# Two-layer recurrent network: gated delta-rule attention with routed expert gating

A Trainium2 kernel in Tile, and a series of changes to it. Each change is traced through the code, then its result is given.

The first layer leaves its results in the DRAM tensors `x2` and `xTp`, and `Attn` then works through 16 groups of tokens, four head pairs to a group. `run` keeps a heap of generator steps keyed by time: `PLAN` gives each stage a slot (48 time units) and a start, and every `yield` re-queues the stage later, so the heap order is the code order of the instructions. TensorE fills the PSUM pools `pj`, `lv`, `ep`, `gp` and `st`, ScalarE does activations and copies, VectorE and GpSimd do elementwise work, and SP issues the loads and stores. Tile derives the semaphores from the code order and hands out the slots of each tag at first writes. `tab` adds order edges between activations that need function tables.

## The inputs

The reference program's inputs, by name, type and shape:

~~~text
L0_attn_x: float32 [8, 1024, 128]
L0_attn_time_mix_k: float32 [1, 1, 128]
L0_attn_time_mix_v: float32 [1, 1, 128]
L0_attn_time_mix_r: float32 [1, 1, 128]
L0_attn_time_decay: float32 [16, 8]
L0_attn_time_first: float32 [16, 8]
L0_attn_Wk: float32 [128, 128]
L0_attn_Wv: float32 [128, 128]
L0_attn_Wr: float32 [128, 128]
L0_attn_Wo: float32 [128, 128]
L0_attn_ln_g: float32 [128]
L0_attn_ln_b: float32 [128]
L0_ffn_w_gate: float32 [352, 128]
L0_ffn_w_up: float32 [352, 128]
L0_ffn_w_down: float32 [128, 352]
L1_attn_Wq: float32 [1024, 128]
L1_attn_Wk: float32 [1024, 128]
L1_attn_Wv: float32 [1024, 128]
L1_attn_wq_conv: float32 [1024, 1, 4]
L1_attn_wk_conv: float32 [1024, 1, 4]
L1_attn_wv_conv: float32 [1024, 1, 4]
L1_attn_Wfa: float32 [128, 128]
L1_attn_Wfb: float32 [1024, 128]
L1_attn_Wb: float32 [8, 128]
L1_attn_Wga: float32 [128, 128]
L1_attn_Wgb: float32 [1024, 128]
L1_attn_A_log: float32 [8]
L1_attn_dt_bias: float32 [8, 128]
L1_attn_o_norm_w: float32 [128]
L1_attn_Wo: float32 [128, 1024]
L1_ffn_W1: float32 [4, 128, 512]
L1_ffn_b1: float32 [4, 512]
L1_ffn_W2: float32 [4, 512, 128]
L1_ffn_b2: float32 [4, 128]
L1_ffn_Wg: float32 [128, 4]
L1_ffn_bg: float32 [4]
~~~

## The kernel

This version passes the check below. Parts that the changes do not touch are left out, as marked.

~~~python
import heapq
from contextlib import ExitStack
import concourse.bass as bass
import concourse.tile as tile
from concourse import mybir
from concourse._compat import with_exitstack
F32 = mybir.dt.float32
I32 = mybir.dt.int32
AF = mybir.ActivationFunctionType
ALU = mybir.AluOpType
AX = mybir.AxisListType
PSUM = bass.MemoryType.PSUM
DRAM = bass.MemoryType.DRAM
P = 128
NBP = 4
NC4 = 4
H = 8
LN_EPS = 1e-5
FI = 352
FCH = ((0, 128), (128, 128), (256, 96))
class K:
    def __init__(self, tc):
        self.tc = tc
        self.nc = tc.nc
    def t(self, pool, shape, tag, dt=F32):
        return pool.tile(shape, dt, name=tag, tag=tag)
def make_ident(nc, ident):
    nc.gpsimd.memset(ident, 0.0)
    nc.gpsimd.affine_select(out=ident, in_=ident, pattern=[[-1, P]], compare_op=ALU.not_equal,
                            fill=1.0, base=0, channel_multiplier=1)
def rsqrt(k, pool, v, n, tag):
    nc = k.nc
    y = k.t(pool, [P, n], tag + "_y")
    t = k.t(pool, [P, n], tag + "_nt")
    nc.vector.tensor_scalar(out=y.bitcast(I32), in0=v.bitcast(I32), scalar1=1, scalar2=None, op0=ALU.logical_shift_right)
    nc.vector.tensor_scalar(out=y.bitcast(I32), in0=y.bitcast(I32), scalar1=-1, scalar2=0x5F3759DF, op0=ALU.mult, op1=ALU.add)
    for _ in range(3):
        nc.gpsimd.tensor_tensor(out=t, in0=y, in1=y, op=ALU.mult)
        nc.gpsimd.tensor_tensor(out=t, in0=t, in1=v, op=ALU.mult)
        nc.gpsimd.tensor_scalar(out=t, in0=t, scalar1=-0.5, scalar2=1.5, op0=ALU.mult, op1=ALU.add)
        nc.gpsimd.tensor_tensor(out=y, in0=y, in1=t, op=ALU.mult)
    return y
def quant(k, pool, src, dst, n, tag, rows=P):
    nc = k.nc
    v3 = lambda a: a.rearrange("p (n k) -> p n k", k=16)
# ... lines 46 to 61 left out
def load_weights(k, I, cst, c0, tmp, ps):
# ... lines 63 to 65 left out
    ld = nc.sync.dma_start
    def w(name, shape, src=None, eng=None, pool=None):
        a = k.t(pool or cst, shape, name)
        (eng or nc.sync).dma_start(out=a, in_=src if src is not None else I[name])
        return a
# ... lines 71 to 130 left out
def value_weights(k, I, D, pool):
    nc = k.nc
    for i in range(4):
        wv = k.t(pool, [P, 256], "wv0")
        nc.sync.dma_start(out=wv, in_=I["wqkvT"][:, 2, 256 * i:256 * i + 256])
        cv = k.t(pool, [P, 4, 256], "cv0")
        nc.sync.dma_start(out=cv, in_=I["convv"][:, :, 256 * i:256 * i + 256].to_broadcast([P, 4, 256]))
        nc.vector.tensor_tensor(out=cv, in0=cv, in1=wv.unsqueeze(1).to_broadcast([P, 4, 256]), op=ALU.mult)
        nc.sync.dma_start(out=D["wv"][i], in_=cv)
def layer0(k, I, D, ctx):
    tc, nc = k.tc, k.nc
    wk = ctx.enter_context(tc.tile_pool(name="p1", bufs=2))
    st1 = ctx.enter_context(tc.tile_pool(name="p1s", bufs=2))
    ps = ctx.enter_context(tc.tile_pool(name="ps1", bufs=8, space=PSUM))
# ... lines 145 to 148 left out
    G = lambda: k.t(ps, [P, 512], "g")
    for bp in range(NBP):
        prev = None
        for c in range(NC4):
# ... lines 153 to 229 left out
            gg = k.t(wk, [P, 512], "g0")
            nc.scalar.activation(out=gg, in_=pd, func=AF.Silu)
            sv = s.rearrange("p j c -> p (j c)")
            nc.vector.tensor_mul(gg, gg, sv)
            x2 = k.t(wk, [P, 4, P], "x2")
            nc.vector.tensor_tensor(out=x2.rearrange("p j c -> p (j c)"), in0=gg,
                                    in1=xg.rearrange("p j c -> p (j c)"), op=ALU.add)
            nc.sync.dma_start(out=D["x2"][g], in_=x2)
            xn2 = layernorm(k, st1, wk, x2, "ln2")
            pt = G()
            for j in range(4):
                nc.tensor.transpose(pt[:, P * j:P * j + P], xn2[:, j, :], k.ident)
            xp = k.t(wk, [P, 2, 256], "xp1")
            nc.scalar.copy(xp.rearrange("p b t -> p (b t)"), pt)
            nc.sync.dma_start(out=D["xTp"][:, 2 * bp:2 * bp + 2, 3 + 256 * c:3 + 256 * c + 256], in_=xp)
def stats(k, pool, srcs, tag):
    nc = k.nc
    n = len(srcs)
    st = k.t(pool, [P, n, 6], tag + "_st")
    mv = k.t(pool, [P, n, 2], tag + "_mv")
    for j, s in enumerate(srcs):
        nc.vector.bn_stats(out=st[:, j, :], in_=s)
        nc.vector.bn_aggr(out=mv[:, j, :], in_=st[:, j, :])
    return mv
def layernorm(k, pool, wk, x, tag):
    nc = k.nc
    mv = stats(k, pool, [x[:, j, :] for j in range(4)], tag)
    v = k.t(pool, [P, 4], tag + "_v")
    nc.vector.tensor_scalar(out=v, in0=mv[:, :, 1], scalar1=LN_EPS, scalar2=None, op0=ALU.add)
    rs = rsqrt(k, pool, v, 4, tag)
    xn = k.t(wk, [P, 4, P], tag + "_xn")
    for j in range(4):
        nc.vector.tensor_scalar(out=xn[:, j, :], in0=x[:, j, :], scalar1=mv[:, j, 0:1], scalar2=rs[:, j:j + 1],
                                op0=ALU.subtract, op1=ALU.mult)
    return xn
def view(a, off, dims):
    return bass.AP(tensor=a.tensor, offset=a.offset + off, ap=[a.ap[0], *dims])
SLOT = 48
PACE = {}
PLAN = (
    (-8, 14, "prep", 0), (-7, 4.5, "beta", 0),
    (-8, 30, "rates", None), (-7, 8, "softplus", None), (-6, 6.8, "decays", None),
    (-7, 4, "conv", None), (-6, 0, "silu", None), (-6, 2.5, "stats", None), (-6, 8.5, "levels", None),
    (-6, 35, "ship", None), (-6, 37, "solve", 3),
    (-1, 25, "merge", None), (-1, 28, "keys", None),
    (-1, 34, "values", None), (0, 2.5, "values_act", None),
    (-1, 42, "gates", None), (0, 4.5, "gates_act", None),
    (0, 3, "state", None), (0, 23, "output", None),
    (0, 4, "route", 0), (0, 13, "expert", None), (1, 2.3, "combine", 3),
)
class Attn:
    def __init__(self, k, I, D, out, ctx):
        self.k, self.I, self.D, self.out = k, I, D, out
        tc, nc = k.tc, k.nc
        E = ctx.enter_context
        pool = lambda name, bufs, **kw: E(tc.tile_pool(name=name, bufs=bufs, **kw))
        self.sb = pool("sb", 1)
        self.pj = pool("pj", 1, space=PSUM)
        self.lv = pool("lv", 1, space=PSUM)
        self.ep = pool("ep", 1, space=PSUM)
        self.gp = pool("gp", 2, space=PSUM)
        self.st = pool("st", 2, space=PSUM)
        self.dr = pool("dr2", 2, space=DRAM)
        self.S = [self.t([P, H, P], "S%d" % b) for b in range(2)]
        self.vf = self.t([P, 8, P], "vf")
        self.af = self.t([P, 8, P], "af")
        self.diag = self.t([P, 32], "diag")
        nc.vector.tensor_reduce(out=self.diag, in_=k.ident.rearrange("p (q t) -> p t q", t=32), axis=AX.X, op=ALU.add)
        self.vt = self.t([P, 8, 64], "vt")
        self.vb = self.t([P, 1024], "vb")
        self.U = self.t([P, 1024], "U")
        for a in (self.vf, self.af, self.vt, self.vb, self.U):
            nc.gpsimd.memset(a, 0.0)
        nc.gpsimd.memset(self.vb[:, 0:1024:33], 1.0)
        self.last = None
    def t(self, shape, tag, bufs=1):
        return self.sb.tile(shape, F32, name=tag, tag=tag, bufs=bufs)
    def G(self):
        return self.k.t(self.gp, [P, 512], "g")
    def E(self):
        return self.k.t(self.ep, [P, 512], "e")
    def Q(self):
        return self.k.t(self.st, [P, 512], "q")
    def tab(self, inst):
        if self.last is not None:
            self.k.tc.add_manual_dep(inst.ins, self.last.name,
                                     mybir.DependencyInfo(mybir.DependencyClass.NoSync, mybir.DependencyReason.DATA),
                                     reason="table order")
        self.last = inst.ins
    def run(self, batches):
        n = 4 * len(batches)
        Bs = {}
        queue = []
        for p in range(n):
            for slot, at, f, which in PLAN:
                if which is None or which == p % 4:
                    queue.append(((p + slot) * SLOT + at, len(queue), f, p, PACE.get(f, 1)))
        heapq.heapify(queue)
        while queue:
            at, m, f, p, pace = heapq.heappop(queue)
            if isinstance(f, str):
                if p // 4 not in Bs:
                    Bs[p // 4] = {"g": batches[p // 4], "pairs": [{} for _ in range(4)]}
                f = getattr(self, f)(Bs[p // 4], p % 4)
                if f is None:
                    continue
            dt = next(f, None)
            if dt is not None:
                heapq.heappush(queue, (at + dt * pace, m, f, p, pace))
    def prep(self, B, i):
        k, nc = self.k, self.k.nc
        bp, c = B["g"] // 4, B["g"] % 4
        xp = B["xp"] = self.t([P, 2, 260], "xp", 3)
        nc.sync.dma_start(out=xp, in_=self.D["xTp"][:, 2 * bp:2 * bp + 2, 256 * c:256 * c + 260])
        yield 4
        fa = B["fa"] = self.t([P, 512], "fa")
        pf = self.E()
        nc.tensor.matmul(pf.rearrange("p (b t) -> p b t", b=2), lhsT=k.wfa, rhs=xp[:, :, 4:260], start=True, stop=True)
        nc.scalar.copy(fa, pf)
        yield 2
        pb = self.E()
        for j in range(4):
            nc.tensor.matmul(pb[:, 8 * j:8 * j + 8], lhsT=self.tok(xp, j), rhs=k.wb, start=True, stop=True)
        be = B["beta"] = self.t([P, 4, H], "beta", 3)
        nc.scalar.copy(be.rearrange("p j h -> p (j h)"), pb[:, :32])
        B["ssq"] = self.t([P, 4, 8], "ssq", 4)
        dt = lambda shape, tag: self.k.t(self.dr, shape, tag)
        B["dM"] = dt([4, 8, 4, 32, 162], "dM")
        B["dB"] = dt([4, P, 8, 96], "dB")
        B["dK"] = dt([4, P, 8, P], "dK")
    def beta(self, B, i):
        be = B["beta"].rearrange("p j h -> p (j h)")
        self.tab(self.k.nc.scalar.activation(out=be, in_=be, func=AF.Sigmoid))
    @staticmethod
    def tok(xp, j, shift=0):
        o = 3 - shift + P * (j % 2)
        return xp[:, j // 2, o:o + P]
    def conv(self, B, i):
        k, nc = self.k, self.k.nc
        V = nc.vector
        r = B["pairs"][i]
        w2 = self.t([P, 2, 256], "wqk")
        nc.sync.dma_start(out=w2, in_=self.I["wqkvT"][:, 0:2, 256 * i:256 * i + 256])
        yield 4
        r["y"] = []
        for hl in range(2):
            for n in range(2):
                q = 1 - n
                pp = k.t(self.pj, [P, 2, 512], "pj")
                for b in range(2):
                    nc.tensor.matmul(pp[:, b, :259], lhsT=w2[:, q, P * hl:P * hl + P], rhs=B["xp"][:, b, 0:259], start=True, stop=True)
                yt = self.t([P, 512], "y", 6)
                y = yt.rearrange("p (b t) -> p b t", b=2)
                w = k.cw[:, q, 2 * i + hl, :]
                nc.scalar.activation(out=y, in_=pp[:, :, 3:259], func=AF.Copy, scale=w[:, 3:4])
                for j in range(3):
                    V.scalar_tensor_tensor(out=y, in0=pp[:, :, j:j + 256], scalar=w[:, j:j + 1], in1=y, op0=ALU.mult, op1=ALU.add)
                r["y"].append(yt)
                yield 8
    def silu(self, B, i):
        r = B["pairs"][i]
        F = r["F"] = self.t([P, 2, 2, 512], "F", 7)
        for hl in range(2):
            for n in range(2):
                self.tab(self.k.nc.scalar.activation(out=F[:, n, hl, :], in_=r["y"][2 * hl + n], func=AF.Silu))
                yield .6
    def stats(self, B, i):
        k, nc = self.k, self.k.nc
        V = nc.vector
        r = B["pairs"][i]
        F = r["F"]
        wd = r["wd"] = self.t([P, 2, 8], "wd", 2)
        pp = k.t(self.pj, [P, 2, 512], "pj")
        Fm = F.rearrange("p i h t -> p i (h t)")
        for n in range(2):
            for u in range(8):
                for qd in range(4):
                    cs = slice(P * u + 32 * qd, P * u + 32 * qd + 32)
                    rows = slice(32 * qd, 32 * qd + 32)
                    if n == 0:
                        nc.tensor.matmul(pp[rows, 0, 64 * u:64 * u + 64].rearrange("p (i t) -> p i t", i=2), lhsT=Fm[:, 0, cs],
                                         rhs=Fm[:, :, cs], start=True, stop=True, tile_position=(0, 32 * qd))
                    else:
                        nc.tensor.matmul(pp[rows, 1, 32 * u:32 * u + 32], lhsT=Fm[:, 1, cs], rhs=Fm[:, 1, cs],
                                         start=True, stop=True, tile_position=(0, 32 * qd))
        dg = self.t([P, 24, 32], "dg")
        V.tensor_tensor(out=dg, in0=pp.rearrange("p a b -> p (a b)")[:, 0:768].rearrange("p (n t) -> p n t", t=32),
                        in1=self.diag.unsqueeze(1).to_broadcast([P, 24, 32]), op=ALU.mult)
        gs = self.t([P, 24], "gs", 2)
        V.tensor_reduce(out=gs, in_=dg, axis=AX.X, op=ALU.add)
        yield 2
        v = self.t([P, 8], "kv_v", 2)
        V.tensor_scalar(out=v, in0=gs[:, 0:16:2], scalar1=128e-6, scalar2=None, op0=ALU.add)
        nc.gpsimd.tensor_copy(wd[:, 1], gs[:, 1:16:2])
        nc.gpsimd.tensor_copy(B["ssq"][:, i], gs[:, 16:24])
        rv = self.t([P, 8], "kv_r", 2)
        V.reciprocal(rv, v)
        V.tensor_tensor(out=wd[:, 0].rearrange("p (h j) -> p h j", h=2), in0=rv.rearrange("p (h j) -> p h j", h=2),
                        in1=B["beta"][:, :, 2 * i:2 * i + 2].rearrange("p j h -> p h j"), op=ALU.mult)
        y = rsqrt(k, self.sb, v, 8, "kv")
        ik = r["ik"] = self.t([P, 8], "ik", 10)
        nc.gpsimd.tensor_tensor(out=ik, in0=y, in1=v, op=ALU.mult)
    def rates(self, B, i):
        k, nc = self.k, self.k.nc
        r = B["pairs"][i]
        RR = r["sp"] = self.t([P, 1024], "R", 2)
        EE = r["E"] = self.t([P, 1024], "E")
        for hl in range(2):
            h = 2 * i + hl
            cs = slice(512 * hl, 512 * hl + 512)
            pz = self.E()
            nc.tensor.matmul(pz, lhsT=k.wfb[:, P * h:P * h + P], rhs=B["fa"], start=True, stop=True)
            dt = k.dt[:, h:h + 1]
            nc.scalar.activation(out=EE[:, cs], in_=pz, func=AF.Abs, bias=dt)
            nc.scalar.activation(out=RR[:, cs], in_=pz, func=AF.Relu, bias=dt)
            yield 3
    def softplus(self, B, i):
        k, nc = self.k, self.k.nc
        V = nc.vector
        r = B["pairs"][i]
        RR, EE = r["sp"], r["E"]
        self.tab(nc.scalar.activation(out=EE, in_=EE, func=AF.Exp, scale=-1.0))
        yield 1
        for hl in range(2):
            cs = slice(512 * hl, 512 * hl + 512)
            L = self.t([P, 512], "L")
            self.tab(nc.scalar.activation(out=L, in_=EE[:, cs], func=AF.Ln, bias=1.0))
            yield .6
            V.tensor_add(RR[:, cs], RR[:, cs], L)
            L = self.t([P, 512], "L")
            V.tensor_scalar(out=L, in0=EE[:, cs], scalar1=1.0, scalar2=-1.0, op0=ALU.add, op1=ALU.add)
            V.tensor_sub(EE[:, cs], EE[:, cs], L)
            yield .6
        V.tensor_add(RR, RR, EE)
    def decays(self, B, i):
        k, nc = self.k, self.k.nc
        r = B["pairs"][i]
        a = r["a"] = r["sp"]
        for hl in range(2):
            h = 2 * i + hl
            cs = slice(512 * hl, 512 * hl + 512)
            self.tab(nc.scalar.activation(out=a[:, cs], in_=r["sp"][:, cs], func=AF.Exp, scale=k.negA[:, h:h + 1]))
    def levels(self, B, i):
        k, nc = self.k, self.k.nc
        V = nc.vector
        r = B["pairs"][i]
        F, tot = r["F"], r["a"]
        M = self.t([P, 8, 162], "M")
        KB = self.t([P, 1024], "KB")
        A = self.t([P, 8, 96], "A")
        V.tensor_tensor(out=KB, in0=F[:, 0].rearrange("p h t -> p (h t)"), in1=tot, op=ALU.mult)
        Fm = F.rearrange("p i h t -> p i (h t)")
        for l in range(7):
            hh = 1 << l
            if l % 2 == 0:
                la = k.t(self.lv, [P, 512], "lv")
            for u in range(8):
                o = la[:, 256 * (l % 2) + 32 * u:256 * (l % 2) + 32 * u + 32]
                if l < 5:
                    for qd in range(4):
                        cs = slice(P * u + 32 * qd, P * u + 32 * qd + 32)
                        rh = Fm[:, :, cs].rearrange("p i (n s t) -> p i n s t", s=2, t=hh)[:, :, :, 1, :]
                        nc.tensor.matmul(o[32 * qd:32 * qd + 32].rearrange("p (i n t) -> p i n t", i=2, t=hh),
                                         lhsT=KB[:, cs], rhs=rh, start=True, stop=True, tile_position=(0, 32 * qd))
                else:
                    if l == 6:
                        o = la[:, 64 * u:64 * u + 64]
                    for b in range(0, P, 2 * hh):
                        L = slice(P * u + b, P * u + b + hh)
                        R = slice(P * u + b + hh, P * u + b + 2 * hh)
                        nc.tensor.matmul(o[b:b + hh], lhsT=KB[:, L], rhs=Fm[:, 1, R], start=True, stop=True,
                                         tile_position=(0, b))
                        nc.tensor.matmul(o[b + hh:b + 2 * hh], lhsT=Fm[:, 0, R], rhs=KB[:, L], start=True, stop=True,
                                         tile_position=(0, b + hh))
            nb = 512 // hh
            tl, tr = tot[:, 0:2 * nb:2], tot[:, 1:2 * nb:2]
            Fr = Fm.rearrange("p i (n s t) -> p i n s t", s=2, t=hh)[:, :, :, 1, :]
            V.tensor_tensor(out=Fr, in0=Fr, in1=view(tl, 0, [[0, 2], [2, nb], [0, hh]]), op=ALU.mult)
            Kl = KB.rearrange("p (n s t) -> p n s t", s=2, t=hh)[:, :, 0, :]
            V.tensor_tensor(out=Kl, in0=Kl, in1=tr.unsqueeze(2).to_broadcast([P, nb, hh]), op=ALU.mult)
            nt = self.t([P, nb], "tot%d" % l, 10 if l == 6 else 1)
            V.tensor_tensor(out=nt, in0=tl, in1=tr, op=ALU.mult)
            tot = nt
# ... lines 513 to 536 left out
    def ship(self, B, i):
        nc = self.k.nc
        M = B["pairs"][i]["M"]
        nc.scalar.copy(M[:, :, 80:162:81], B["pairs"][i]["wd"].rearrange("p q u -> p u q"))
        for qd in range(4):
            nc.sync.dma_start(out=B["dM"][i, :, qd].rearrange("u s e -> s u e"), in_=M[32 * qd:32 * qd + 32])
    def solve(self, B, i):
        k, nc = self.k, self.k.nc
        V = nc.vector
# ... lines 546 to 578 left out
        Z = self.t([P, 256], "Z")
# ... lines 580 to 611 left out
    def merge(self, B, i):
# ... lines 613 to 615 left out
        AK = self.t([P, 8, 96], "AK")
# ... lines 617 to 620 left out
        for qd in range(4):
            rows = slice(32 * qd, 32 * qd + 32)
            nc.sync.dma_start(out=vf[rows, :, rows], in_=B["dV"][i, :, qd].rearrange("u s t -> s u t"))
            nc.sync.dma_start(out=af[rows, :, rows], in_=B["dA"][i, :, qd].rearrange("u s t -> s u t"))
            if qd < 3:
                cs = slice(32, 64) if qd == 1 else slice(0, 32)
                nc.sync.dma_start(out=vt[rows, :, cs], in_=B["dT"][i, :, qd].rearrange("u s t -> s u t"))
        yield 4
        fs = self.t([P, 8, 64], "fs")[:, :, 0:32]
        pf = self.G()
        for b in (0, 64):
            L, R = slice(b, b + 32), slice(b + 32, b + 64)
            for u in range(8):
                nc.tensor.matmul(pf[L, 32 * u:32 * u + 32], lhsT=AK[R, u, 0:32], rhs=vf[R, u, R], start=True, stop=True,
                                 tile_position=(b + 32, b))
            nc.scalar.mul(fs[L], pf[L, 0:256].rearrange("p (u t) -> p u t", u=8), -1.0)
        yield 2
        for b in (0, 64):
            L, R = slice(b, b + 32), slice(b + 32, b + 64)
            for u in range(8):
                nc.tensor.matmul(pf[L, 256 + 32 * u:288 + 32 * u], lhsT=vt[L, u, 0:32], rhs=fs[L, u, :], start=True, stop=True,
                                 tile_position=(b, b))
            nc.scalar.copy(vf[L, :, R], pf[L, 256:512].rearrange("p (u t) -> p u t", u=8))
        yield 2
        pt = self.G()
        L, R = slice(0, 32), slice(32, 64)
        for u in range(8):
            nc.tensor.matmul(pt[R, 32 * u:32 * u + 32], lhsT=fs[L, u, :], rhs=vt[L, u, 0:32], start=True, stop=True,
                             tile_position=(0, 32))
        nc.scalar.copy(vt[R, :, 0:32], pt[R, 0:256].rearrange("p (u t) -> p u t", u=8))
        yield 2
        L, R = slice(0, 64), slice(64, 128)
        f2 = self.t([P, 8, 64], "fs")
        pf = self.G()
        for u in range(8):
            nc.tensor.matmul(pf[L, 64 * u:64 * u + 64], lhsT=AK[R, u, 32:96], rhs=vf[R, u, R], start=True, stop=True,
                             tile_position=(64, 0))
        nc.scalar.mul(f2[L], pf[L].rearrange("p (u t) -> p u t", u=8), -1.0)
        yield 2
        pf = self.G()
        for u in range(8):
            nc.tensor.matmul(pf[L, 64 * u:64 * u + 64], lhsT=vt[L, u, :], rhs=f2[L, u, :], start=True, stop=True,
                             tile_position=(0, 0))
        nc.scalar.copy(vf[L, :, R], pf[L].rearrange("p (u t) -> p u t", u=8))
    def values(self, B, i):
        k, nc = self.k, self.k.nc
        wv = self.t([P, 4, 256], "wv")
        nc.sync.dma_start(out=wv, in_=self.D["wv"][i])
        yield 4
        vN = B["pairs"][i]["vN"] = self.t([P, 2, 2, 2, P], "vN")
        for c in range(2):
            pv = self.G()
            for b in range(2):
                for j in range(4):
                    nc.tensor.matmul(pv[:, 256 * b:256 * b + 256], lhsT=self.tok(B["xp"], 2 * b + c, 3 - j), rhs=wv[:, j, :],
                                     start=(j == 0), stop=(j == 3))
                yield 2
            nc.scalar.copy(vN[:, c].rearrange("p b h d -> p (b h d)"), pv)
    def values_act(self, B, i):
        r = B["pairs"][i]
        vN = r["vN"].rearrange("p c b h d -> p c (b h d)")
        for c in range(2):
            self.tab(self.k.nc.scalar.activation(out=vN[:, c], in_=vN[:, c], func=AF.Silu))
            yield 1
    def state(self, B, i):
        k, nc = self.k, self.k.nc
        V = nc.vector
        r = B["pairs"][i]
        F, kb, vN, vf, af = r["F"], r["kb"], r["vN"], self.vf, self.af
        if i == 0 and B["g"] % 4 == 0:
            for s in self.S:
                nc.gpsimd.memset(s, 0.0)
        so = r["so"] = self.t([P, 2, 2, 2], "so", 2)
        jk = self.t([P, P], "junk")
        Sm = self.t([P, 512], "Sm")
        Q = [(b, hl, slice(P * (2 * b + hl), P * (2 * b + hl) + P)) for b in range(2) for hl in range(2)]
        for c in range(2):
            cols = lambda q, hl, b: F[:, q, hl, P * (2 * b + c):P * (2 * b + c) + P]
            S0 = [self.S[b][:, 2 * i + hl, :] if c == 0 else Sm[:, cs] for b, hl, cs in Q]
            S1 = [self.S[b][:, 2 * i + hl, :] if c == 1 else Sm[:, cs] for b, hl, cs in Q]
            pr = self.Q()
            for (b, hl, cs), S in zip(Q, S0):
                nc.tensor.matmul(pr[:, cs], lhsT=cols(0, hl, b), rhs=S, start=True, stop=True)
            yield 1.5
            rr = self.t([P, 512], "rr")
            for b, hl, cs in Q:
                u = 4 * hl + 2 * b + c
                V.scalar_tensor_tensor(out=rr[:, cs], in0=vN[:, c, b, hl, :], scalar=r["ik"][:, u:u + 1], in1=pr[:, cs],
                                       op0=ALU.mult, op1=ALU.subtract)
            yield 1.5
            pu = self.Q()
            for b, hl, cs in Q:
                nc.tensor.matmul(pu[:, cs], lhsT=vf[:, 4 * hl + 2 * b + c, :], rhs=rr[:, cs], start=True, stop=True)
            yield 1.5
            u = self.t([P, 512], "u")
            nc.scalar.copy(u, pu)
            yield 1
            pS = self.Q()
            for b, hl, cs in Q:
                nc.tensor.matmul(pS[:, cs], lhsT=kb[:, 4 * hl + 2 * b + c, :], rhs=u[:, cs], start=True, stop=True)
            yield 1.5
            for (b, hl, cs), S, Sn in zip(Q, S0, S1):
                n = 4 * hl + 2 * b + c
                V.scalar_tensor_tensor(out=Sn, in0=S, scalar=r["gam"][:, n:n + 1], in1=pS[:, cs], op0=ALU.mult, op1=ALU.add)
            pq = self.Q()
            for (b, hl, cs), S in zip(Q, S0):
                nc.tensor.matmul(pq[:, cs], lhsT=cols(1, hl, b), rhs=S, start=True, stop=False)
                nc.tensor.matmul(pq[:, cs], lhsT=af[:, 4 * hl + 2 * b + c, :], rhs=u[:, cs], start=False, stop=True)
            yield 2.5
            nc.scalar.copy(vN[:, c].rearrange("p b h d -> p (b h d)"), pq)
            for b, hl, cs in Q:
                nc.scalar.activation(out=jk, in_=vN[:, c, b, hl, :], func=AF.Square, accum_out=so[:, hl, b, c:c + 1])
    def keys(self, B, i):
        kb = B["pairs"][i]["kb"] = self.t([P, 8, P], "kb")
        self.k.nc.sync.dma_start(out=kb, in_=B["dK"][i])
    def gates(self, B, i):
        k, nc = self.k, self.k.nc
        if i == 0:
            ga = B["ga"] = self.t([P, 512], "ga")
            pg = self.G()
            nc.tensor.matmul(pg.rearrange("p (b t) -> p b t", b=2), lhsT=k.wga, rhs=B["xp"][:, :, 3:259], start=True, stop=True)
            nc.scalar.copy(ga, pg)
        yield 2
        wgb = self.t([P, 256], "wgb")
        nc.sync.dma_start(out=wgb, in_=self.I["wgbT"][:, 256 * i:256 * i + 256])
        B["pairs"][i]["sg"] = []
        for c in range(2):
            pg = self.G()
            for b in range(2):
                nc.tensor.matmul(pg[:, 256 * b:256 * b + 256], lhsT=B["ga"][:, P * (2 * b + c):P * (2 * b + c) + P], rhs=wgb,
                                 start=True, stop=True)
            sg = self.t([P, 512], "sg", 2)
            nc.scalar.copy(sg, pg)
            B["pairs"][i]["sg"].append(sg)
            yield 1
    def gates_act(self, B, i):
        r = B["pairs"][i]
        for sg in r["sg"]:
            self.tab(self.k.nc.scalar.activation(out=sg, in_=sg, func=AF.Sigmoid))
            yield .6
    def output(self, B, i):
        k, nc = self.k, self.k.nc
        V = nc.vector
        r = B["pairs"][i]
        o, so = r["vN"], r["so"]
        wo = self.t([P, 2, P], "wo")
        nc.sync.dma_start(out=wo, in_=self.I["wo1T"][:, 2 * i:2 * i + 2, :])
        nc.gpsimd.tensor_scalar(out=wo, in0=wo, scalar1=k.onw[:, 0:1], scalar2=None, op0=ALU.mult)
        v = self.t([P, 8], "ov", 2)
        nc.gpsimd.tensor_scalar(out=v, in0=B["ssq"][:, i], scalar1=128e-5 * P,
                                scalar2=16384e-11 * P, op0=ALU.mult, op1=ALU.add)
        nc.gpsimd.tensor_tensor(out=v, in0=v, in1=so.rearrange("p h b c -> p (h b c)"), op=ALU.add)
        nc.gpsimd.tensor_scalar(out=v, in0=v, scalar1=1.0 / P, scalar2=None, op0=ALU.mult)
        y = rsqrt(k, self.sb, v, 8, "oy")
        yield 5
        if i == 0:
            B["s1"] = self.t([P, 2, 2, P], "s1")
        for c in range(2):
            sg = r["sg"][c]
            pt = self.G()
            for b in range(2):
                for hl in range(2):
                    cs = slice(P * (2 * b + hl), P * (2 * b + hl) + P)
                    n = 4 * hl + 2 * b + c
                    V.scalar_tensor_tensor(out=sg[:, cs], in0=o[:, c, b, hl, :], scalar=y[:, n:n + 1], in1=sg[:, cs],
                                           op0=ALU.mult, op1=ALU.mult)
                    nc.tensor.transpose(pt[:, cs], sg[:, cs], k.ident)
            yield 1.5
            oT = self.t([P, 512], "oT")
            nc.scalar.copy(oT, pt)
            yield 1
            pw = self.G()[:, 0:256]
            for b in range(2):
                for hl in range(2):
                    nc.tensor.matmul(pw[:, P * b:P * b + P], lhsT=oT[:, P * (2 * b + hl):P * (2 * b + hl) + P], rhs=wo[:, hl, :],
                                     start=(hl == 0), stop=(hl == 1))
            yield 1.5
            s1, pw = B["s1"][:, :, c, :], pw.rearrange("p (b d) -> p b d", b=2)
            if i == 0:
                nc.scalar.copy(s1, pw)
            else:
                V.tensor_tensor(out=s1, in0=s1, in1=pw, op=ALU.add)
    def route(self, B, i):
        k, nc = self.k, self.k.nc
        V = nc.vector
# ... lines 806 to 810 left out
        V.tensor_tensor(out=lg, in0=pl[:, 0:16].rearrange("p (j e) -> p j e", j=4),
                        in1=k.bg.unsqueeze(1).to_broadcast([P, 4, 4]), op=ALU.add)
        yield 2
        mx = self.t([P, 4], "mx")
        V.tensor_reduce(out=mx, in_=lg, axis=AX.X, op=ALU.max)
        oh = B["oh"] = self.t([P, 4, 4], "oh")
        V.tensor_tensor(out=oh, in0=lg, in1=mx.unsqueeze(2).to_broadcast([P, 4, 4]), op=ALU.is_equal)
        free = self.t([P, 4], "free")
        V.tensor_scalar(out=free, in0=oh[:, :, 0], scalar1=-1.0, scalar2=1.0, op0=ALU.mult, op1=ALU.add)
        for e in range(1, 4):
            V.tensor_tensor(out=oh[:, :, e], in0=oh[:, :, e], in1=free, op=ALU.mult)
            if e < 3:
                V.tensor_tensor(out=free, in0=free, in1=oh[:, :, e], op=ALU.subtract)
        yield 4
        acc = B["acc"] = self.t([P, 512], "acc")
        po = self.E()
        ohT = self.t([P, 512], "w2")[:4]
        for j in range(4):
            nc.tensor.transpose(po[:4, P * j:P * j + P], oh[:, j, :], k.ident)
        nc.scalar.copy(ohT, po[:4, :])
        yield 1
        pb = self.E()
        for j in range(4):
            nc.tensor.matmul(pb[:, P * j:P * j + P], lhsT=ohT[:, P * j:P * j + P], rhs=k.b2, start=True, stop=True)
        nc.scalar.copy(acc, pb)
    def expert(self, B, e):
        k, nc = self.k, self.k.nc
        V = nc.vector
        w1 = self.t([P, 512], "w1")
        nc.sync.dma_start(out=w1, in_=self.I["w1"][e])
        w2 = self.t([P, 4, P], "w2")
        nc.sync.dma_start(out=w2, in_=self.I["w2"][e].rearrange("(b p) d -> p b d", p=P))
        yield 4
        xp = B["xp"]
        for b in range(2):
            hT = []
            for f in range(0, 4, 2):
                ph = self.E().rearrange("p (f t) -> p f t", f=2)
                hf = self.t([P, 2, 256], "hf", 2)
                for n in range(2):
                    nc.tensor.matmul(ph[:, n, :], lhsT=w1[:, P * (f + n):P * (f + n) + P], rhs=xp[:, b, 3:259], start=True, stop=True)
                yield 1
                for n in range(2):
                    self.tab(nc.scalar.activation(out=hf[:, n, :], in_=ph[:, n, :], func=AF.Gelu, bias=k.b1[:, e, f + n:f + n + 1]))
                    hT.append(hf[:, n, :])
                yield 2
            py = self.E()
# ... lines 858 to 861 left out
            yield 3
            oh, acc = B["oh"], B["acc"]
            for j in range(2):
                cs = slice(256 * b + P * j, 256 * b + P * j + P)
                V.scalar_tensor_tensor(out=acc[:, cs], in0=py[:, P * j:P * j + P], scalar=oh[:, 2 * b + j, e:e + 1],
                                       in1=acc[:, cs], op0=ALU.mult, op1=ALU.add)
            yield 1
    def combine(self, B, i):
        nc = self.k.nc
        V = nc.vector
        acc = B["acc"]
        self.tab(nc.scalar.activation(out=acc, in_=acc, func=AF.Silu))
        x2 = self.t([P, 512], "w1")
        nc.sync.dma_start(out=x2, in_=self.D["x2"][B["g"]].rearrange("p j c -> p (j c)"))
        yield 3
        V.tensor_mul(acc, acc, B["s1"].rearrange("p b c d -> p (b c d)"))
        V.tensor_add(acc, acc, x2)
        bp, c = B["g"] // 4, B["g"] % 4
        for b in range(2):
            nc.sync.dma_start(out=self.out[2 * bp + b, 256 * c:256 * c + 256, :].rearrange("(j t) c -> t j c", t=P),
                              in_=acc[:, 256 * b:256 * b + 256].rearrange("p (j c) -> p j c", j=2))
@with_exitstack
def tile_recurrent_d2(ctx, tc, I, out, debug=None):
    k = K(tc)
    E = ctx.enter_context
    cst = E(tc.tile_pool(name="cst", bufs=1))
    dr = E(tc.tile_pool(name="dr", bufs=1, space=DRAM))
    D = {"x2": k.t(dr, [16, P, 4, P], "dx2"), "wv": k.t(dr, [4, P, 4, 256], "dwv"), "xTp": k.t(dr, [P, 8, 1028], "dxTp")}
    with ExitStack() as c1:
        c0 = c1.enter_context(tc.tile_pool(name="c0", bufs=1))
        with tc.tile_pool(name="tmp", bufs=2) as tmp, tc.tile_pool(name="ps0", bufs=2, space=PSUM) as ps:
# ... lines 893 to 895 left out
    with ExitStack() as c2:
        at = Attn(k, I, D, out, c2)
        at.run([4 * b + c for b in range(NBP) for c in range(NC4)])
_OUTS = [((8, 1024, 128), "float32")]
def lay(inputs):
# ... lines 901 to 912 left out
    d["wqkvT"] = c(np.stack([g["L1_attn_W" + n].T for n in "qkv"], 1))
    d["conv"] = c(np.stack([g["L1_attn_w%s_conv" % n].reshape(8, 128, 4).transpose(1, 0, 2) for n in "qk"], 1))
    d["convv"] = c(g["L1_attn_wv_conv"].reshape(1024, 4).T).reshape(1, 4, 1024)
    d["wfaT"], d["wfbT"], d["wbT"] = c(g["L1_attn_Wfa"].T), c(g["L1_attn_Wfb"].T), c(g["L1_attn_Wb"].T)
    d["wgaT"], d["wgbT"] = c(g["L1_attn_Wga"].T), c(g["L1_attn_Wgb"].T)
    d["alog"] = g["L1_attn_A_log"].reshape(1, 8)
    d["dt"] = c(g["L1_attn_dt_bias"].T)
    d["onw"] = g["L1_attn_o_norm_w"].reshape(128, 1)
    d["wo1T"] = c(g["L1_attn_Wo"].reshape(128, 8, 128).transpose(2, 1, 0))
# ... lines 922 to 925 left out
def kernel(**inputs):
# ... lines 927 to 930 left out
    for name, a in lay(inputs).items():
        arrays[f"in_{name}_dram"] = a
        I[name] = nc.dram_tensor(f"in_{name}_dram", a.shape, mybir.dt.from_np(a.dtype), kind="ExternalInput").ap()
    shape, dtype = _OUTS[0]
    out = nc.dram_tensor("out_0_dram", shape, F32, kind="ExternalOutput").ap()
# ... lines 936 to 940 left out
~~~

## The check

Each version is built for the chip and then run in the instruction-level simulator with its race detector on. The run must end, and the outputs must be finite and agree with the reference within bounds. A version can fail by a data race (a PSUM bank conflict among them), a semaphore race, a deadlock, NaN or inf, wrong values, a read of memory that it has not written, or a refusal by the build. The simulator fills memory that was never written with NaN and refuses most reads of bytes that still belong to an earlier tile. Tile gives a tile its slot at its first write; tiles of one tag take their slots in the order in which the code first writes them, while other ready work may be reordered; a deadlock over slots is found when the kernel is built.

## Change 1, to the kernel above

~~~diff
--- before.py
+++ after.py
@@ -293,8 +293,8 @@
         self.S = [self.t([P, H, P], "S%d" % b) for b in range(2)]
         self.vf = self.t([P, 8, P], "vf")
         self.af = self.t([P, 8, P], "af")
-        self.diag = self.t([P, 32], "diag")
-        nc.vector.tensor_reduce(out=self.diag, in_=k.ident.rearrange("p (q t) -> p t q", t=32), axis=AX.X, op=ALU.add)
+        self.one = self.t([P, 1], "one")
+        nc.gpsimd.memset(self.one, 1.0)
         self.vt = self.t([P, 8, 64], "vt")
         self.vb = self.t([P, 1024], "vb")
         self.U = self.t([P, 1024], "U")
@@ -399,29 +399,27 @@
         r = B["pairs"][i]
         F = r["F"]
         wd = r["wd"] = self.t([P, 2, 8], "wd", 2)
-        pp = k.t(self.pj, [P, 2, 512], "pj")
-        Fm = F.rearrange("p i h t -> p i (h t)")
-        for n in range(2):
-            for u in range(8):
-                for qd in range(4):
-                    cs = slice(P * u + 32 * qd, P * u + 32 * qd + 32)
-                    rows = slice(32 * qd, 32 * qd + 32)
-                    if n == 0:
-                        nc.tensor.matmul(pp[rows, 0, 64 * u:64 * u + 64].rearrange("p (i t) -> p i t", i=2), lhsT=Fm[:, 0, cs],
-                                         rhs=Fm[:, :, cs], start=True, stop=True, tile_position=(0, 32 * qd))
-                    else:
-                        nc.tensor.matmul(pp[rows, 1, 32 * u:32 * u + 32], lhsT=Fm[:, 1, cs], rhs=Fm[:, 1, cs],
-                                         start=True, stop=True, tile_position=(0, 32 * qd))
-        dg = self.t([P, 24, 32], "dg")
-        V.tensor_tensor(out=dg, in0=pp.rearrange("p a b -> p (a b)")[:, 0:768].rearrange("p (n t) -> p n t", t=32),
-                        in1=self.diag.unsqueeze(1).to_broadcast([P, 24, 32]), op=ALU.mult)
-        gs = self.t([P, 24], "gs", 2)
-        V.tensor_reduce(out=gs, in_=dg, axis=AX.X, op=ALU.add)
-        yield 2
+        pp = self.Q()
+        for hl in range(2):
+            q2, k2 = [self.t([P, 512], "sq", 2) for _ in range(2)]
+            V.tensor_tensor(out=q2, in0=F[:, 0, hl], in1=F[:, 1, hl], op=ALU.mult)
+            nc.scalar.activation(out=k2, in_=F[:, 0, hl], func=AF.Square)
+            yield 1
+            for n, a in ((0, q2), (1, k2)):
+                for j in range(4):
+                    o = 8 * n + 4 * hl + j
+                    nc.tensor.matmul(pp[:, o:o + 1], lhsT=a[:, P * j:P * j + P], rhs=self.one, start=True, stop=True)
+            q2 = self.t([P, 512], "sq", 2)
+            nc.scalar.activation(out=q2, in_=F[:, 1, hl], func=AF.Square)
+            yield 1
+            for j in range(4):
+                o = 16 + 4 * hl + j
+                nc.tensor.matmul(pp[:, o:o + 1], lhsT=q2[:, P * j:P * j + P], rhs=self.one, start=True, stop=True)
+            yield 1
         v = self.t([P, 8], "kv_v", 2)
-        V.tensor_scalar(out=v, in0=gs[:, 0:16:2], scalar1=128e-6, scalar2=None, op0=ALU.add)
-        nc.gpsimd.tensor_copy(wd[:, 1], gs[:, 1:16:2])
-        nc.gpsimd.tensor_copy(B["ssq"][:, i], gs[:, 16:24])
+        V.tensor_scalar(out=v, in0=pp[:, 8:16], scalar1=128e-6, scalar2=None, op0=ALU.add)
+        nc.scalar.copy(wd[:, 1], pp[:, 0:8])
+        nc.scalar.copy(B["ssq"][:, i], pp[:, 16:24])
         rv = self.t([P, 8], "kv_r", 2)
         V.reciprocal(rv, v)
         V.tensor_tensor(out=wd[:, 0].rearrange("p (h j) -> p h j", h=2), in0=rv.rearrange("p (h j) -> p h j", h=2),
~~~

The change computes the sums in `stats` with elementwise products and matmuls against `self.one` into a `Q()` tile, replacing the diagonal extraction from a `pj` tile. Two things are to be checked: whether `pp` and the tiles of `state` can share the two `q` slots without a circular wait, and whether `pp` columns 0:8, 8:16 and 16:24 hold the sums that `wd[:, 1]`, `v` and `B["ssq"]` need.

`stats` of pair p+6 and `state` of pair p run in one slot. `state` writes `pr` at 3 and reads it at 4.5, writes `pu` at 6 and copies it at 7.5, writes `pS` at 8.5 and reads it at 10 ahead of writing `pq`. The matmuls of `stats` first write `pp` at 3.5, and its readers are issued at 8.5. Beside `pp` only one of `pr`, `pu` and `pS` is ever live, so each `q` first write needs only accesses issued earlier in the code. All waits point backwards and no circle can close.

`conv` uses `q = 1 - n`, so `F[:, 0]` is key and `F[:, 1]` is query. With `o = 8 * n + 4 * hl + j`, then `o = 16 + 4 * hl + j`, columns 0:8 hold key times query, 8:16 key squared and 16:24 query squared, each summed over 128 partitions by `self.one`. These are what `wd[:, 1]`, `v` and `B["ssq"]` took from `gs`, and `4 * hl + j` equals the old `u`. Each column has one matmul; the Trainium skill's PSUM page says a start clears bits, never data, so finished columns survive.

Verdict: it passes the check.

Result: the version passed the check.

## Change 2, on top of change 1

~~~diff
--- before.py
+++ after.py
@@ -265,11 +265,10 @@
 def view(a, off, dims):
     return bass.AP(tensor=a.tensor, offset=a.offset + off, ap=[a.ap[0], *dims])
 SLOT = 48
-PACE = {}
 PLAN = (
     (-8, 14, "prep", 0), (-7, 4.5, "beta", 0),
     (-8, 30, "rates", None), (-7, 8, "softplus", None), (-6, 6.8, "decays", None),
-    (-7, 4, "conv", None), (-6, 0, "silu", None), (-6, 2.5, "stats", None), (-6, 8.5, "levels", None),
+    (-7, 12, "conv", None), (-6, 0, "silu", None), (-6, 2.2, "stats", None), (-6, 8.5, "levels", None),
     (-6, 35, "ship", None), (-6, 37, "solve", 3),
     (-1, 25, "merge", None), (-1, 28, "keys", None),
     (-1, 34, "values", None), (0, 2.5, "values_act", None),
@@ -323,10 +322,10 @@
         for p in range(n):
             for slot, at, f, which in PLAN:
                 if which is None or which == p % 4:
-                    queue.append(((p + slot) * SLOT + at, len(queue), f, p, PACE.get(f, 1)))
+                    queue.append(((p + slot) * SLOT + at, len(queue), f, p))
         heapq.heapify(queue)
         while queue:
-            at, m, f, p, pace = heapq.heappop(queue)
+            at, m, f, p = heapq.heappop(queue)
             if isinstance(f, str):
                 if p // 4 not in Bs:
                     Bs[p // 4] = {"g": batches[p // 4], "pairs": [{} for _ in range(4)]}
@@ -335,7 +334,7 @@
                     continue
             dt = next(f, None)
             if dt is not None:
-                heapq.heappush(queue, (at + dt * pace, m, f, p, pace))
+                heapq.heappush(queue, (at + dt, m, f, p))
     def prep(self, B, i):
         k, nc = self.k, self.k.nc
         bp, c = B["g"] // 4, B["g"] % 4
@@ -378,14 +377,14 @@
                 pp = k.t(self.pj, [P, 2, 512], "pj")
                 for b in range(2):
                     nc.tensor.matmul(pp[:, b, :259], lhsT=w2[:, q, P * hl:P * hl + P], rhs=B["xp"][:, b, 0:259], start=True, stop=True)
-                yt = self.t([P, 512], "y", 6)
+                yt = self.t([P, 512], "y", 4)
                 y = yt.rearrange("p (b t) -> p b t", b=2)
                 w = k.cw[:, q, 2 * i + hl, :]
                 nc.scalar.activation(out=y, in_=pp[:, :, 3:259], func=AF.Copy, scale=w[:, 3:4])
                 for j in range(3):
                     V.scalar_tensor_tensor(out=y, in0=pp[:, :, j:j + 256], scalar=w[:, j:j + 1], in1=y, op0=ALU.mult, op1=ALU.add)
                 r["y"].append(yt)
-                yield 8
+                yield 6
     def silu(self, B, i):
         r = B["pairs"][i]
         F = r["F"] = self.t([P, 2, 2, 512], "F", 7)
@@ -401,7 +400,7 @@
         wd = r["wd"] = self.t([P, 2, 8], "wd", 2)
         pp = self.Q()
         for hl in range(2):
-            q2, k2 = [self.t([P, 512], "sq", 2) for _ in range(2)]
+            q2, k2 = [self.t([P, 512], "y", 4) for _ in range(2)]
             V.tensor_tensor(out=q2, in0=F[:, 0, hl], in1=F[:, 1, hl], op=ALU.mult)
             nc.scalar.activation(out=k2, in_=F[:, 0, hl], func=AF.Square)
             yield 1
@@ -409,7 +408,7 @@
                 for j in range(4):
                     o = 8 * n + 4 * hl + j
                     nc.tensor.matmul(pp[:, o:o + 1], lhsT=a[:, P * j:P * j + P], rhs=self.one, start=True, stop=True)
-            q2 = self.t([P, 512], "sq", 2)
+            q2 = self.t([P, 512], "y", 4)
             nc.scalar.activation(out=q2, in_=F[:, 1, hl], func=AF.Square)
             yield 1
             for j in range(4):
@@ -462,7 +461,7 @@
     def decays(self, B, i):
         k, nc = self.k, self.k.nc
         r = B["pairs"][i]
-        a = r["a"] = r["sp"]
+        a = r["a"] = self.t([P, 1024], "a")
         for hl in range(2):
             h = 2 * i + hl
             cs = slice(512 * hl, 512 * hl + 512)
@@ -665,20 +664,19 @@
         wv = self.t([P, 4, 256], "wv")
         nc.sync.dma_start(out=wv, in_=self.D["wv"][i])
         yield 4
-        vN = B["pairs"][i]["vN"] = self.t([P, 2, 2, 2, P], "vN")
+        pp = B["pairs"][i]["pv"] = k.t(self.pj, [P, 2, 512], "pj")
         for c in range(2):
-            pv = self.G()
+            pv = pp[:, c, :]
             for b in range(2):
                 for j in range(4):
                     nc.tensor.matmul(pv[:, 256 * b:256 * b + 256], lhsT=self.tok(B["xp"], 2 * b + c, 3 - j), rhs=wv[:, j, :],
                                      start=(j == 0), stop=(j == 3))
                 yield 2
-            nc.scalar.copy(vN[:, c].rearrange("p b h d -> p (b h d)"), pv)
     def values_act(self, B, i):
         r = B["pairs"][i]
-        vN = r["vN"].rearrange("p c b h d -> p c (b h d)")
+        vN = r["vN"] = self.t([P, 2, 2, 2, P], "vN")
         for c in range(2):
-            self.tab(self.k.nc.scalar.activation(out=vN[:, c], in_=vN[:, c], func=AF.Silu))
+            self.tab(self.k.nc.scalar.activation(out=vN[:, c].rearrange("p b h d -> p (b h d)"), in_=r["pv"][:, c, :], func=AF.Silu))
             yield 1
     def state(self, B, i):
         k, nc = self.k, self.k.nc
@@ -741,20 +739,21 @@
         yield 2
         wgb = self.t([P, 256], "wgb")
         nc.sync.dma_start(out=wgb, in_=self.I["wgbT"][:, 256 * i:256 * i + 256])
-        B["pairs"][i]["sg"] = []
+        B["pairs"][i]["pg"] = []
         for c in range(2):
             pg = self.G()
             for b in range(2):
                 nc.tensor.matmul(pg[:, 256 * b:256 * b + 256], lhsT=B["ga"][:, P * (2 * b + c):P * (2 * b + c) + P], rhs=wgb,
                                  start=True, stop=True)
-            sg = self.t([P, 512], "sg", 2)
-            nc.scalar.copy(sg, pg)
-            B["pairs"][i]["sg"].append(sg)
+            B["pairs"][i]["pg"].append(pg)
             yield 1
     def gates_act(self, B, i):
         r = B["pairs"][i]
-        for sg in r["sg"]:
-            self.tab(self.k.nc.scalar.activation(out=sg, in_=sg, func=AF.Sigmoid))
+        r["sg"] = []
+        for pg in r["pg"]:
+            sg = self.t([P, 512], "sg", 2)
+            self.tab(self.k.nc.scalar.activation(out=sg, in_=pg, func=AF.Sigmoid))
+            r["sg"].append(sg)
             yield .6
     def output(self, B, i):
         k, nc = self.k, self.k.nc
~~~

The change retimes `conv` and `stats`, shares tag `y`, separates `a`, removes `PACE`, and leaves value and gate projections in PSUM until `values_act` and `gates_act`. Two things are to be checked: whether `conv` and `values` can alternate on the one `pj` slot without a circular wait, and whether other `G()` users can wait while `gates` holds both `g` slots without blocking `gates_act`.

`conv` writes its `pj` tile at 16, 22, 28 and 34 of a slot, and the `activation` and three `scalar_tensor_tensor` reads follow in the same step. `values` writes its tile from 38 to 44; `values_act` reads it at 2.5 and 3.5 of the next slot, before `conv` returns at 16. The `vN` slot it needs was last read by `output` at 32. Each taker of the one `pj` slot waits only on earlier code, so the two alternate.

`gates` writes its `pg` tiles at 44 and 45, and the Sigmoids read them at 4.5 and 5.1 of the next slot. By the printed yields `output` calls `G()` from 28 to 34.5 and `merge` from 29 to 37, outside that span. The Sigmoids need `sg` slots, last read at 28 and 32, and their `tab` predecessors `silu`, `combine`, `values_act` and, for the second Sigmoid in some slots, `beta`, which touch no `g` tile. A waiting `G()` user cannot hold them back.

Tag `y` has 4 slots at every call; `silu` reads the last `conv` tile at 1.8, before `stats` at 2.2.

Verdict: it passes the check.

Result: the version passed the check.

## Change 3, on top of change 1

~~~diff
--- before.py
+++ after.py
@@ -269,7 +269,7 @@
 PLAN = (
     (-8, 14, "prep", 0), (-7, 4.5, "beta", 0),
     (-8, 30, "rates", None), (-7, 8, "softplus", None), (-6, 6.8, "decays", None),
-    (-7, 4, "conv", None), (-6, 0, "silu", None), (-6, 2.5, "stats", None), (-6, 8.5, "levels", None),
+    (-7, 4, "conv", None), (-6, 0, "silu", None), (-6, 2.2, "stats", None), (-6, 8.5, "levels", None),
     (-6, 35, "ship", None), (-6, 37, "solve", 3),
     (-1, 25, "merge", None), (-1, 28, "keys", None),
     (-1, 34, "values", None), (0, 2.5, "values_act", None),
@@ -323,10 +323,10 @@
         for p in range(n):
             for slot, at, f, which in PLAN:
                 if which is None or which == p % 4:
-                    queue.append(((p + slot) * SLOT + at, len(queue), f, p, PACE.get(f, 1)))
+                    queue.append(((p + slot) * SLOT + at, len(queue), f, p))
         heapq.heapify(queue)
         while queue:
-            at, m, f, p, pace = heapq.heappop(queue)
+            at, m, f, p = heapq.heappop(queue)
             if isinstance(f, str):
                 if p // 4 not in Bs:
                     Bs[p // 4] = {"g": batches[p // 4], "pairs": [{} for _ in range(4)]}
@@ -335,7 +335,7 @@
                     continue
             dt = next(f, None)
             if dt is not None:
-                heapq.heappush(queue, (at + dt * pace, m, f, p, pace))
+                heapq.heappush(queue, (at + dt, m, f, p))
     def prep(self, B, i):
         k, nc = self.k, self.k.nc
         bp, c = B["g"] // 4, B["g"] % 4
~~~

The change starts `stats` at 2.2 instead of 2.5 and drops the `PACE` factor from the queue entries of `run`. Two things are to be checked: whether all four `silu` writes to `F` are still issued before `stats` reads them, and whether `pp` and the tiles of `state` still take and free the two `q` slots without a circular wait.

`silu` starts at 0 and yields .6 after each activation, so `F[:, 0, 0]`, `F[:, 1, 0]`, `F[:, 0, 1]` and `F[:, 1, 1]` are written at 0, 0.6, 1.2 and 1.8. `stats` of the same pair starts at 2.2 of the same slot. `PACE` is empty, so the dropped factor was 1 and every other step keeps its time; `m` is unique, so heap ties never reach `f`. All four writes precede the reads in code order, and Tile orders them as writes before reads.

`stats` now runs its steps one unit apart from 2.2, so `pp` is first written at 3.2 and read at 8.2. In that slot `state` writes `pr` at 3 and reads it at 4.5, then writes `pu` at 6 and copies it at 7.5. `pp` is therefore live beside `pr` and later beside `pu`, two tiles for two slots. `pS` comes at 8.5, after the last reads of `pu` and `pp`, and is itself read at 10 before `pq` is written. Every `q` wait is on earlier code, so no circle forms.

Verdict: it passes the check.

Result: the version passed the check.

## Change 4, on top of change 2

~~~diff
--- before.py
+++ after.py
@@ -274,7 +274,7 @@
     (-1, 34, "values", None), (0, 2.5, "values_act", None),
     (-1, 42, "gates", None), (0, 4.5, "gates_act", None),
     (0, 3, "state", None), (0, 23, "output", None),
-    (0, 4, "route", 0), (0, 13, "expert", None), (1, 2.3, "combine", 3),
+    (0, 9, "route", 0), (0, 12, "expert", None), (1, 2.3, "combine", 3),
 )
 class Attn:
     def __init__(self, k, I, D, out, ctx):
@@ -819,7 +819,7 @@
             if e < 3:
                 V.tensor_tensor(out=free, in0=free, in1=oh[:, :, e], op=ALU.subtract)
         yield 4
-        acc = B["acc"] = self.t([P, 512], "acc")
+        acc = B["acc"] = self.t([P, 512], "acc", 2)
         po = self.E()
         ohT = self.t([P, 512], "w2")[:4]
         for j in range(4):
@@ -868,7 +868,7 @@
         V = nc.vector
         acc = B["acc"]
         self.tab(nc.scalar.activation(out=acc, in_=acc, func=AF.Silu))
-        x2 = self.t([P, 512], "w1")
+        x2 = self.t([P, 512], "x2")
         nc.sync.dma_start(out=x2, in_=self.D["x2"][B["g"]].rearrange("p j c -> p (j c)"))
         yield 3
         V.tensor_mul(acc, acc, B["s1"].rearrange("p b c d -> p (b c d)"))
~~~

The change starts `route` at 9 and `expert` at 12, gives `acc` two slots, and moves the `x2` tile of `combine` to its own tag. Two things are to be checked: whether `ohT` and the `w2` of `expert` can share the one `w2` slot without a circular wait through the `E()` slot, and whether `route` writes `acc` before `expert` accumulates into it.

In the slot of a group's first pair, `expert` starts at 12 and issues the load of its `w2` tile, which takes the one slot of tag `w2`. `route` starts at 9, and its `yield 2` and `yield 4` bring it to 15. There the transposes fill `po` in the one `e` slot, and `nc.scalar.copy(ohT, po[:4, :])` makes the first write of `ohT`, also tagged `w2`.

That copy waits for the slot held by `expert`'s weights. Those weights are multiplied with the `hT` blocks to give `py`, so they are released only after `py` is computed. `expert` resumes at 16 with `ph = self.E()` and reaches `py = self.E()` at 22; both need the `e` slot. `po` keeps that slot until the copy has read it. The copy waits on `w2`, `w2` on `py`, `py` on `e`, and `e` on the copy, with one slot in each tag.

For `acc`, `route` issues its write at 16 and `expert` accumulates at 25, so that order is right, but the circle stops both stages before either instruction can run.

Verdict: it deadlocks.

Result: the version deadlocked.

~~~text
DeadlockException: Deadlock detected!
Tile w1_8099 (needed by I-8100, InstDMACopy from kernel.py::837) is waiting for a slot of tag 'w1' (without tag= or offset=, a tile's tag is its name) of pool 'sb' (bufs=1); all of that tag's slots are held by w1_7354.
Tile xp_10393 (needed by I-10394, InstDMACopy from kernel.py::342) is waiting for a slot of tag 'xp' (without tag= or offset=, a tile's tag is its name) of pool 'sb' (bufs=3); all of that tag's slots are held by xp_4389, xp_5443, xp_7375.
Tile x2_13168 (needed by I-13169, InstDMACopy from kernel.py::872) is waiting for a slot of tag 'x2' (without tag= or offset=, a tile's tag is its name) of pool 'sb' (bufs=1); all of that tag's slots are held by x2_10150.
[cut]
~~~
